# A change to a kernel

A Trainium2 kernel in raw Bass. Each change is traced through the code before it is run; then its result is given, and at the end why.

## The inputs

The reference program's inputs, by name, type and shape:

~~~text
x: float32 [128, 128, 128]
adj: float32 [128, 128, 128]
L0_gnn_epsilon: float32 []
L0_gnn_W1: float32 [128, 512]
L0_gnn_b1: float32 [512]
L0_gnn_rms_weight: float32 [512]
L0_gnn_W2: float32 [512, 128]
L0_gnn_b2: float32 [128]
L0_ffn_gate_w: float32 [128, 16]
L0_ffn_gate_b: float32 [16]
L0_ffn_w1: float32 [16, 128, 256]
L0_ffn_b1: float32 [16, 256]
L0_ffn_w2: float32 [16, 256, 128]
L0_ffn_b2: float32 [16, 128]
L0_ffn_gamma: float32 [128]
L0_ffn_beta: float32 [128]
~~~

## The kernel

This version passes the check below. Parts that the changes do not touch are left out, as marked.

~~~python
import concourse.bass as bass
from concourse import mybir
from contextlib import ExitStack
P = 128
NB = 128
GB = 4
NG = NB // GB
D = 128
H = 512
HC = H // P
E = 16
TOPK = 2
F = 256
FC = F // P
TOK = NB * P
ROW = D + 4
TILE = 256
TH = TILE // P
CAP = TOK + TILE
NT = TOK * TOPK // TILE + E - 1
CAP_T = CAP // TILE
FIRST = 8
CUTS = tuple(range(4, 26, 3))
FULL_AT = 29
NS = len(CUTS) + 2
NQ = NS * E
WROW = F + FC * D + FC
SKIP = 1 << 20
RING = 3
RING2 = 6
LN_EPS = 1e-5
RMS_EPS = 1e-6
def gnn_moe(nc, x, adj_t, eps, w1, b1, rms_w, w2, b2, gate_w, gate_b, w_exp, b2_exp, gamma, beta, out):
    fp32, bf16, i32, u32 = mybir.dt.float32, mybir.dt.bfloat16, mybir.dt.int32, mybir.dt.uint32
    ALU, ACT, AX = mybir.AluOpType, mybir.ActivationFunctionType, mybir.AxisListType
    dispatched = nc.dram_tensor("dispatched", [(E + 1) * CAP, ROW], fp32, kind="Internal").ap()
    combined = nc.dram_tensor("combined", [TOK * TOPK, D], fp32, kind="Internal").ap()
    r_row = nc.dram_tensor("r_row", [RING, GB, P], fp32, kind="Internal").ap()
    b2_split = nc.dram_tensor("b2_split", [3, E * D], bf16, kind="Internal").ap()
    combined_by_node = combined.rearrange("(n b k) d -> n b k d", n=P, k=TOPK)
    ctx = ExitStack()
    with ctx:
        def sb(name, shape, dt=fp32):
            return ctx.enter_context(nc.sbuf_tensor(name, shape, dt))
        def sem(name):
            return ctx.enter_context(nc.semaphore(name))
        def ring_of(name, n):
            return [sem(f"{name}{k}") for k in range(n)]
# ... lines 49 to 52 left out
        before = sb("before", [P, P], bf16)
# ... lines 54 to 68 left out
        ln_eps = sb("ln_eps", [P, 1])
# ... lines 70 to 82 left out
        xs = sb("xs", [P, NB, D])
        adj_sb = sb("adj_sb", [P, RING, GB, P])
        bn = sb("bn", [P, 2, RING, GB, 3])
        msv = sb("msv", [P, RING, GB])
        sd = sb("sd", [P, 3, RING, GB])
        rs = sb("rs", [P, 3, RING, GB])
# ... lines 89 to 122 left out
        first_table = sb("first_table", [1, FIRST, 2], i32)
# ... lines 124 to 128 left out
        table = sb("table", [1, NT, 2], i32)
        pad_row = sb("pad_row", [1, E], i32)
        pad = sb("pad", [P, TH, ROW])
        tin = sb("tin", [P, RING2, TH, ROW])
        wts = sb("wts", [P, RING2, WROW])
        tut = sb("tut", [P, 2, TILE])
        hid = sb("hid", [P, 2, FC, TILE])
        tdest = sb("tdest", [P, RING2, TH], i32)
        share = sb("share", [P, 2, TH, TOPK])
        share_sum = sb("share_sum", [P, 2, TH])
        share_inv = sb("share_inv", [P, 2, TH])
        gate = sb("gate", [P, 2, TH])
        tout = sb("tout", [P, RING2, TH, D])
        moe = sb("moe", [P, RING, GB, TOPK, D])
        n3 = room[:, 0:RING * GB * D].rearrange("p (k j d) -> p k j d", k=RING, j=GB)
        g3 = xn
        o3 = agg[:].rearrange("p k (j d) -> p k j d", d=D)
        bank = [ctx.enter_context(nc.psum_tensor(f"bank{k}", [P, 512], fp32)) for k in range(8)]
        h_ps, agg_ps, out_ps, q_ps, misc_ps = bank[0:4], bank[4], bank[5], bank[6], bank[7]
        tut_ps, hid_ps, exp_ps = bank[0:2], bank[2:4], bank[4:6]
        y_ps = bank[0:RING]
        w1_in = sem("w1_in")
        eps_in = sem("eps_in")
        mid_in = sem("mid_in")
        late_in = sem("late_in")
        made = sem("made")
        ini = sem("ini")
# ... lines 156 to 219 left out
        tin_in = ring_of("tin_in", RING2)
        wts_in = ring_of("wts_in", RING2)
        t_tr = sem("t_tr")
        t_ut = sem("t_ut")
        t_h = sem("t_h")
        t_relu = sem("t_relu")
        t_exp = sem("t_exp")
        t_sum = sem("t_sum")
        t_inv = sem("t_inv")
        t_gate = sem("t_gate")
        t_o = sem("t_o")
        beta_in = sem("beta_in")
        t_out = sem("t_out")
        t_scat = ring_of("t_scat", RING2)
# ... lines 234 to 236 left out
        p_sd = sem("p_sd")
        p_rs = sem("p_rs")
# ... lines 239 to 243 left out
        def count(i, n, per=1, each=RING):
            return per * n if i is None else i * (per * each) + per * n
        def has(i, g, n=NG):
            return i is not None or 0 <= g < n
        def pipeline(eng, step, first, lead, turns, last, each=RING):
            for t in range(first, lead):
                step(None, t)
            with eng.Fori(0, turns) as i:
                for k in range(each):
                    step(i, lead + k)
            for t in range(lead + turns * each, last):
                step(None, t)
        P1 = (-7, 7, (NG - 7 - 7) // RING, NG + 3)
        P2 = (-1, 7, (NB - 2) // RING2, NT + 1)
        P3 = (-2, 7, (NG - 2 - 7) // RING, NG + 3)
        N_MADE = 6
        N_MADE2 = 16
        def pad_rows(r):
            return dispatched[bass.ds(r, TILE), :].rearrange("(p a) w -> p a w", a=TH)
        block = ctx.enter_context(nc.Block())
        @block.sync
        def _(sp):
            sp.dma_start(w1_sb[:], w1).then_inc(w1_in, 16)
            sp.dma_start(b1_sb[:], b1).then_inc(w1_in, 16)
            def step(i, t):
                g = t + 7
                if has(i, g):
                    k = g % RING
                    if g >= RING:
                        sp.wait_ge(bn_done[0], count(i, g - RING + 1))
                    b = count(i, g, GB)
                    sp.dma_start(xs[:, bass.ds(b, GB), :], x[:, bass.ds(b, GB), :]).then_inc(x_in[k], 16)
                g = t + 5
                if has(i, g):
                    k = g % RING
                    if g >= RING:
                        sp.wait_ge(agg_done, count(i, g - RING + 1))
                    sp.dma_start(adj_sb[:, k], adj_t[:, bass.ds(count(i, g, GB), GB), :]).then_inc(adj_in[k], 16)
                g = t + 1
                if has(i, g):
                    k = g % RING
                    sp.wait_ge(rb_out, count(i, g + 1))
                    sp.dma_start(r_row[k], rms_r[:, k, :]).then_inc(r_moved[k], 16)
                    sp.wait_ge(r_moved[k], count(i, g // RING + 1, 16, 1))
                    sp.dma_start(rms_b[:, k], r_row[k].rearrange("j n -> (j n)").partition_broadcast(P))\
                        .then_inc(rb_in[k], 16)
                if i is None and t == -5:
                    sp.dma_start(w2_sb[:], w2).then_inc(mid_in, 16)
            pipeline(sp, step, *P1)
            sp.wait_ge(b2_cut, 1)
            sp.dma_start(b2_split.rearrange("k (e d) -> e k d", d=D), b2e_part[:]).then_inc(b2_moved, 16)
            sp.wait_ge(b2_moved, 16)
            sp.dma_start(b2e[:], b2_split).then_inc(b2_in, 16)
            sp.wait_ge(made2, N_MADE2)
            sp.dma_start(pad_rows(E * CAP), pad[:]).then_inc(padded, 16)
            def tile_step(i, t, entries=table):
                n = t + 4
                if has(i, n, NT):
                    k = n % RING2
                    at = count(i, n, 1, RING2)
                    _, (r, w) = nc.values_load_multi_w_load_instructions(
                        entries[0:1, bass.ds(at, 1), :].rearrange("p t q -> p (t q)"),
                        engines=[mybir.EngineType.SP], min_val=0, max_val=E * CAP)
                    w = nc.s_assert_within(w, 0, (E - 1) * P)
                    if n >= RING2:
                        sp.wait_ge(t_out, count(i, n - RING2 + 1, 1, RING2))
                    sp.dma_start(tin[:, k], dispatched[bass.ds(r, TILE), :].rearrange("(a p) w -> p a w", p=P))\
                        .then_inc(tin_in[k], 16)
                    sp.dma_start(wts[:, k], w_exp[bass.ds(w, P), :]).then_inc(wts_in[k], 16)
            sp.wait_ge(first_done, 1)
            for k in range(RING):
                sp.wait_ge(scattered[k], 16 * GB * TOPK * len(range(k, FULL_AT, RING)))
            for n in range(RING2):
                tile_step(None, n - 4, first_table)
            sp.wait_ge(pad_done, 1)
            _, starts = nc.values_load_multi_w_load_instructions(
                pad_row[0:1, 0:E // 2], engines=[mybir.EngineType.SP], min_val=0, max_val=E * CAP)
            for r in starts:
                sp.dma_start(pad_rows(r), pad[:]).then_inc(padded, 16)
            for n in range(RING2, FIRST):
                tile_step(None, n - 4, first_table)
            sp.wait_ge(padded, 16 * (E + 1))
            sp.wait_ge(table_done, 1)
            for k in range(RING):
                sp.wait_ge(scattered[k], 16 * GB * TOPK * len(range(k, NG, RING)))
            pipeline(sp, tile_step, FIRST - 4, FIRST - 4, (NT - FIRST) // RING2, NT, RING2)
            for k in range(RING2):
                sp.wait_ge(t_scat[k], 16 * TH * len(range(k, NT, RING2)))
            def post_step(i, t):
                g = t + 2
                if has(i, g):
                    k = g % RING
                    if g >= RING:
                        sp.wait_ge(p_y, count(i, g - RING + 1))
                    sp.dma_start(moe[:, k], combined_by_node[:, bass.ds(count(i, g, GB), GB)])\
                        .then_inc(moe_in[k], 16)
                g = t - 3
                if has(i, g):
                    k = g % RING
                    sp.wait_ge(p_o, count(i, g + 1))
                    sp.dma_start(out[:, bass.ds(count(i, g, GB), GB), :], o3[:, k]).then_inc(stored[k], 16)
            pipeline(sp, post_step, *P3)
            for k in range(RING):
                sp.wait_ge(stored[k], 16 * len(range(k, NG, RING)))
        @block.gpsimd
        def _(pool):
            nc.gpsimd.memset(ident[:], 0.0).then_inc(ini, 1)
            nc.gpsimd.memset(ln_eps[:], LN_EPS).then_inc(made, 1)
            nc.gpsimd.memset(ln_eps4[:], 4 * LN_EPS).then_inc(made, 1)
            nc.gpsimd.memset(rms_eps[:], RMS_EPS).then_inc(made, 1)
            nc.gpsimd.memset(ones_f[:], 1.0).then_inc(made, 1)
            pool.wait_ge(ini, 1)
            nc.gpsimd.affine_select(out=ident[:], in_=ident[:], compare_op=ALU.not_equal, fill=1.0, base=0,
                                    pattern=[[-1, P]], channel_multiplier=1).then_inc(made, 1)
            nc.gpsimd.memset(ones_b[:], 1.0).then_inc(made, 1)
            nc.gpsimd.memset(before[:], 1.0).then_inc(ini2, 1)
            nc.gpsimd.memset(rows[:], 0.0).then_inc(ini2, 1)
            nc.gpsimd.memset(pad[:], 0.0).then_inc(ini2, 1)
            nc.gpsimd.memset(carry[:, 0], 0.0).then_inc(made2, 1)
            nc.gpsimd.iota(iota_e[:], pattern=[[1, E]], base=0, channel_multiplier=0).then_inc(made2, 1)
            nc.gpsimd.iota(base_i[:], pattern=[[CAP, E]], base=0, channel_multiplier=0).then_inc(made2, 1)
            nc.gpsimd.iota(iota_ti[:], pattern=[[P, 2]], base=0, channel_multiplier=1).then_inc(made2, 1)
            pool.wait_ge(ini2, 3)
            nc.gpsimd.affine_select(out=before[:], in_=before[:], compare_op=ALU.is_gt, fill=0.0, base=0,
                                    pattern=[[1, P]], channel_multiplier=-1).then_inc(made2, 1)
            for values, full, back in ((cap_t[:], CAP_T, (1 - E) * CAP_T), (jump[:, 1], 1, 1 - E)):
                nc.gpsimd.memset(values[:, :, 0:E - 1], float(full)).then_inc(made2, 1)
                nc.gpsimd.memset(values[:, 0:NS - 1, E - 1:E], float(back)).then_inc(made2, 1)
                nc.gpsimd.memset(values[:, NS - 1:NS, E - 1:E], float(full)).then_inc(made2, 1)
            for k in range(RING):
                nc.gpsimd.iota(rows[:, k, :, :, D:D + 1].bitcast(i32).rearrange("p b c o -> p (b c) o"),
                               pattern=[[1, GB * TOPK], [1, 1]], base=(k - RING) * GB * TOPK,
                               channel_multiplier=NB * TOPK).then_inc(made2, 1)
            nc.gpsimd.iota(pad[:, :, D:D + 1].bitcast(i32), pattern=[[0, TH], [0, 1]], base=SKIP,
                           channel_multiplier=0).then_inc(made2, 1)
            nc.gpsimd.memset(hot[:], 0.0).then_inc(made2, 1)
            pool.wait_ge(made2, N_MADE2)
            def step(i, t):
                g = t - 3
                if has(i, g):
                    k = g % RING
                    pool.wait_ge(slot_done, count(i, g + 1))
                    pool.wait_ge(dest_done, count(i, g + 1))
                    pool.wait_ge(gap_done, count(i, g + 1))
                    pool.nop(nofuse=True)
                    for n in range(GB * TOPK):
                        nc.gpsimd.indirect_dma_start(
                            dispatched, bass.IndirectOffsetOnAxis(slot_i[:, k, n:n + 1], 0),
                            rows[:, k, n // TOPK, n % TOPK, :], None).then_inc(scattered[k], 16)
            pipeline(pool, step, *P1)
            def tile_step(i, t):
                n = t - 1
                if has(i, n, NT):
                    k = n % RING2
                    pool.wait_ge(t_out, count(i, n + 1, 1, RING2))
                    pool.nop(nofuse=True)
                    for a in range(TH):
                        nc.gpsimd.indirect_dma_start(
                            combined, bass.IndirectOffsetOnAxis(tdest[:, k, a:a + 1], 0),
                            tout[:, k, a, :], None, bounds_check=TOK * TOPK - 1, oob_is_err=False)\
                            .then_inc(t_scat[k], 16)
            pipeline(pool, tile_step, *P2, RING2)
        @block.tensor
        def _(pe):
            pe.wait_ge(w1_in, 32)
            pe.wait_ge(made, N_MADE)
            for c in range(HC):
                last = nc.tensor.transpose(h_ps[0][:, c * P:(c + 1) * P], w1_sb[:, c * P:(c + 1) * P], ident[:])
            last.then_inc(gram_tr, 1)
            pe.wait_ge(gram_ev, 3)
            for c in range(HC):
                nc.tensor.matmul(h_ps[1][:, 0:D], w1t_sb[:, c, :], w1t_sb[:, c, :],
                                 start=(c == 0), stop=(c == HC - 1))
            for c in range(HC):
# ... lines 418 to 422 left out
            def step(i, t):
                def hidden(c):
                    if t >= 1:
                        pe.wait_ge(z_done, count(i, HC * (t - 1) + c + 1, 1, RING * HC))
                    nc.tensor.matmul(h_ps[c][:, :], w1_sb[:, c * P:(c + 1) * P], agg[:, t % RING],
                                     start=True, stop=True).then_inc(h_done, 1)
                def out_layer(g, graphs):
                    for j in graphs:
                        for c in range(HC):
                            last = nc.tensor.matmul(out_ps[:, j * D:(j + 1) * D],
                                                    work[:, g % RING, c, j * P:(j + 1) * P], w2_sb[:, c, :],
                                                    start=(c == 0), stop=(c == HC - 1))
                    return last
# ... lines 436 to 467 left out
                if has(i, g):
                    k = g % RING
                    pe.wait_ge(rs_done[2], count(i, g + 1))
                    if has(i, g + 1):
                        pe.wait_ge(agg_out, count(i, g + 2))
                    nc.tensor.transpose(agg_ps[0:GB, 0:P], rs[:, 2, k, :], ident[:]).then_inc(rb_done, 1)
                g = t + 2
                if has(i, g):
# ... lines 476 to 525 left out
                if i is None and t == NG - 1:
                    pe.wait_ge(hist_done, NS - 1)
                    pe.wait_ge(ms_out, NG)
                    for j in range(GB):
                        last = nc.tensor.matmul(q_ps[:, 0:(NS - 1) * E].rearrange("p (s e) -> p s e", e=E), ones_b[:],
                                                hist[:, :, j, :], start=(j == 0), stop=(j == GB - 1))
                    last.then_inc(past_done, 1)
            pipeline(pe, step, *P1)
            pe.wait_ge(carry_done, NG)
            pe.wait_ge(slote_done, NG)
            pe.wait_ge(ms_out, NG)
            for j in range(GB):
                last = nc.tensor.matmul(misc_ps[:, 0:E], ones_b[:], carry[:, NG % RING, j, :],
                                        start=(j == 0), stop=(j == GB - 1))
            last.then_inc(tot_done, 1)
            pe.wait_ge(cols_done, 1)
            for q in range(2):
                for half in range(2):
                    last = nc.tensor.transpose(q_ps[0:1, (2 * q + half) * P:(2 * q + half + 1) * P],
                                               t_c[:, q, half:half + 1], ident[:])
            last.then_inc(rows_done, 1)
            def tile_step(i, t):
                n = t - 1
                if has(i, n, NT):
                    e = pe.value_load(table[0:1, bass.ds(count(i, n, 1, RING2), 1), 1], min_val=0,
                                      max_val=(E - 1) * D)
                n = t + 1
                if has(i, n, NT):
                    k = n % RING2
                    pe.wait_ge(tin_in[k], count(i, n // RING2 + 1, 16, 1))
                    if n >= 2:
                        pe.wait_ge(t_ut, count(i, n - 1, 1, RING2))
                    for a in range(TH):
                        last = nc.tensor.transpose(tut_ps[n % 2][:, a * P:(a + 1) * P], tin[:, k, a, 0:D],
                                                   ident[:])
                    last.then_inc(t_tr, 1)
                n = t
                if has(i, n, NT):
                    k = n % RING2
                    pe.wait_ge(wts_in[k], count(i, n // RING2 + 1, 16, 1))
                    pe.wait_ge(t_ut, count(i, n + 1, 1, RING2))
                    if n >= 2:
                        pe.wait_ge(t_relu, count(i, n - 1, 1, RING2))
                    for c in range(FC):
                        last = nc.tensor.matmul(hid_ps[n % 2][:, c * TILE:(c + 1) * TILE],
                                                wts[:, k, c * P:(c + 1) * P], tut[:, n % 2, :],
                                                start=True, stop=True)
                    last.then_inc(t_h, 1)
                n = t - 1
                if has(i, n, NT):
                    k = n % RING2
                    pe.wait_ge(t_relu, count(i, n + 1, 1, RING2))
                    if n >= 2:
                        pe.wait_ge(t_out, count(i, n - 1, 1, RING2))
                    nc.tensor.matmul(exp_ps[n % 2][:, 0:TH * D].rearrange("p (a d) -> p a d", d=D), ones_b[0:3, :],
                                     b2e[0:3, bass.ds(e, D)].unsqueeze(1).broadcast_to([3, TH, D]),
                                     start=True, stop=False)
                    for a in range(TH):
                        for c in range(FC):
                            last = nc.tensor.matmul(exp_ps[n % 2][:, a * D:(a + 1) * D],
                                                    hid[:, n % 2, c, a * P:(a + 1) * P],
                                                    wts[:, k, F + c * D:F + (c + 1) * D],
                                                    start=False, stop=(a == TH - 1 and c == FC - 1))
                    last.then_inc(t_o, 1)
            pe.wait_ge(x1_done, NG)
            pe.wait_ge(table_done, 1)
            pe.wait_ge(b2_in, 16)
            pipeline(pe, tile_step, *P2, RING2)
            def post_step(i, t):
                g = t
                if has(i, g):
                    k = g % RING
                    pe.wait_ge(moe_in[k], count(i, g // RING + 1, 16, 1))
                    if g >= RING:
                        pe.wait_ge(p_n, count(i, g - RING + 1))
                    nc.tensor.matmul(y_ps[k][:, :], ident[:], moe[:, k, :, 0, :], start=True, stop=False)
                    nc.tensor.matmul(y_ps[k][:, :], ident[:], moe[:, k, :, 1, :], start=False, stop=True)\
                        .then_inc(p_y, 1)
            pipeline(pe, post_step, *P3)
        @block.scalar
        def _(act):
            act.dma_start(eps_sb[:], eps.partition_broadcast(P)).then_inc(eps_in, 16)
            act.dma_start(rms_sb[:], rms_w).then_inc(eps_in, 16)
            act.dma_start(gw_sb[:], gate_w).then_inc(mid_in, 16)
            act.dma_start(b2_sb[:], b2.partition_broadcast(P)).then_inc(mid_in, 16)
# ... lines 611 to 616 left out
            def step(i, t):
                g = t + 3
                if has(i, g):
                    act.wait_ge(bn_done[0], count(i, g + 1))
                    nc.scalar.activation(sd[:, 0, g % RING, :], bn[:, 0, g % RING, :, 2], ACT.Sqrt,
                                         bias=ln_eps[:, 0:1], scale=1.0 / D).then_inc(sd_done[0], 1)
                g = t - 2
                if has(i, g):
                    act.wait_ge(bn_done[1], count(i, g + 1))
                    nc.scalar.activation(sd[:, 1, g % RING, :], bn[:, 1, g % RING, :, 2], ACT.Sqrt,
                                         bias=ln_eps4[:, 0:1], scale=4.0 / D).then_inc(sd_done[1], 1)
                g = t + 1
                if has(i, g):
                    act.wait_ge(ms_out, count(i, g + 1))
                    nc.scalar.activation(sd[:, 2, g % RING, :], msv[:, g % RING], ACT.Sqrt, bias=rms_eps[:, 0:1],
                                         scale=1.0 / H).then_inc(sd_done[2], 1)
                g = t + 2
                if has(i, g):
# ... lines 635 to 675 left out
                if has(i, g):
                    for c in range(HC):
                        act.wait_ge(z_done, count(i, HC * g + c + 1, 1, RING * HC))
                        z = work[:, g % RING, c, :]
                        nc.scalar.activation(z, z, ACT.Silu, scale=rms_sb[:, c:c + 1]).then_inc(s_done, 1)
            pipeline(act, step, *P1)
            act.wait_ge(pad_done, 1)
            _, starts = nc.values_load_multi_w_load_instructions(
                pad_row[0:1, E // 2:E], engines=[mybir.EngineType.Activation], min_val=0, max_val=E * CAP)
            for r in starts:
                act.dma_start(pad_rows(r), pad[:]).then_inc(padded, 16)
            def tile_step(i, t):
                n = t
                if has(i, n, NT):
                    k = n % RING2
                    if n >= 2:
                        act.wait_ge(t_o, count(i, n - 1, 1, RING2))
                    act.wait_ge(t_h, count(i, n + 1, 1, RING2))
                    for c in range(FC):
                        last = nc.scalar.activation(
                            hid[:, n % 2, c, :], hid_ps[n % 2][:, c * TILE:(c + 1) * TILE], ACT.Relu,
                            bias=wts[:, k, F + FC * D + c:F + FC * D + c + 1], scale=2.0)
                    last.then_inc(t_relu, 1)
                    if n >= 2:
                        act.wait_ge(t_gate, count(i, n - 1, 1, RING2))
                    nc.scalar.activation(share[:, n % 2], tin[:, k, :, D + 1:D + 1 + TOPK], ACT.Exp)\
                        .then_inc(t_exp, 1)
            pipeline(act, tile_step, *P2, RING2)
            def post_step(i, t):
                g = t - 1
                if has(i, g):
                    k = g % RING
                    if g >= RING:
                        act.wait_ge(p_g, count(i, g - RING + 1))
                    act.wait_ge(p_nb, count(i, g + 1))
                    act.nop(nofuse=True)
                    for j in range(GB):
                        last = nc.scalar.activation(n3[:, k, j, :], y_ps[k][:, j * D:(j + 1) * D], ACT.Identity,
                                                    bias=nb[:, 0, k, j:j + 1], scale=rs[:, 0, k, j:j + 1])
                    last.then_inc(p_n, 1)
                g = t
                if has(i, g):
                    k = g % RING
                    act.wait_ge(p_bn, count(i, g + 1))
                    nc.scalar.activation(sd[:, 0, k, :], bn[:, 0, k, :, 2], ACT.Sqrt, bias=ln_eps[:, 0:1],
                                         scale=1.0 / D)\
                        .then_inc(p_sd, 1)
            pipeline(act, post_step, *P3)
        @block.vector
        def _(dve):
            n = [0]
            def link(ins):
                n[0] += 1
                ins.then_inc(tab, 1)
                dve.wait_ge(tab, n[0])
            def setup_gram():
# ... lines 732 to 737 left out
                dve.wait_ge(eps_in, 32)
                nc.vector.tensor_scalar(eps_ident[:], ident[:], eps_sb[:, 0:1], None, ALU.mult)\
                    .then_inc(eps_made, 1)
                dve.wait_ge(gram_mm, 1)
                nc.vector.tensor_copy(gram[:], h_ps[1][:, 0:D]).then_inc(gram_out, 1)
                nc.vector.tensor_scalar(cross[:], h_ps[2][:, 0:1], 2.0, None, ALU.mult).then_inc(gram_out, 1)
                nc.vector.tensor_copy(b1_norm[:], h_ps[3][:, 0:1]).then_inc(gram_out, 1)
                dve.wait_ge(eps_made, 1)
                dve.wait_ge(gram_out, 3)
            def setup_out():
                dve.wait_ge(mid_in, 16 * 4)
                nc.vector.tensor_scalar(gw2_sb[:], gw_sb[:], 2.0, None, ALU.mult).then_inc(gw2_made, 1)
            def setup_tiles():
                dve.wait_ge(made2, N_MADE2)
                dve.wait_ge(late_in, 16 * 3)
                link(nc.vector.tensor_copy(base_e[:], base_i[:]))
                link(nc.vector.tensor_copy(iota_t[:], iota_ti[:]))
                link(nc.vector.tensor_copy(iota_ef[:], iota_e[:]))
                link(nc.vector.tensor_copy(b2e_part[:, 0], b2e_sb[:]))
                link(nc.vector.tensor_tensor(b2e_rest[:, 0], b2e_sb[:], b2e_part[:, 0], ALU.subtract))
                link(nc.vector.tensor_copy(b2e_part[:, 1], b2e_rest[:, 0]))
                link(nc.vector.tensor_tensor(b2e_rest[:, 1], b2e_rest[:, 0], b2e_part[:, 1], ALU.subtract))
                nc.vector.tensor_copy(b2e_part[:, 2], b2e_rest[:, 1]).then_inc(b2_cut, 1)
            def tiles_of(totals, s, n, more):
                link(nc.vector.tensor_scalar(nt_i[:, 0, s:s + n, :], totals, float(more), None, ALU.add))
                link(nc.vector.tensor_single_scalar(nt_i[:, 1, s:s + n, :], nt_i[:, 0, s:s + n, :],
                                                    TILE.bit_length() - 1, op=ALU.arith_shift_right))
            def running_sum(s, n):
                for step in range(4):
                    a, b = run[:, step % 2, s:s + n, :], run[:, (step + 1) % 2, s:s + n, :]
                    link(nc.vector.tensor_tensor(b[:, :, E // 2:], a[:, :, E // 2:],
                                                 a[:, :, E // 2 - (1 << step):E // 2 + E - (1 << step)], ALU.add))
            flat = lambda a: a.rearrange("p s e -> p (s e)")
            def segments(s, n):
                link(nc.vector.tensor_tensor(run[:, 0, s:s + n, E // 2:], upto_t[:, s + 1:s + 1 + n, :],
                                             upto_t[:, s:s + n, :], ALU.subtract))
                running_sum(s, n)
                link(nc.vector.tensor_tensor(end_t[:, s:s + n, :], run[:, 0, s:s + n, E // 2:],
                                             sum_t[:, s:s + n].unsqueeze(2).broadcast_to([P, n, E]), ALU.add))
                link(nc.vector.tensor_tensor(flat(jump[:, 0, s:s + n]), flat(upto_t[:])[:, s * E + 1:(s + n) * E + 1],
                                             flat(upto_t[:])[:, (s + 1) * E:(s + n + 1) * E], ALU.subtract))
                link(nc.vector.tensor_tensor(jump[:, 0, s:s + n], jump[:, 0, s:s + n], cap_t[:, s:s + n], ALU.add))
# ... lines 780 to 806 left out
            def pair_statistics(ln, k, q, rows_of_two):
                return nc.vector.bn_stats(bn[:, ln, k, 2 * q:2 * q + 2, :].rearrange("p j s -> p (j s)"),
                                          rows_of_two.rearrange("p j d -> p d j"))
            def statistics(ln, i, g):
                for q in range(GB // 2):
                    last = pair_statistics(ln, g % RING, q, xs[:, bass.ds(count(i, g, GB) + 2 * q, 2), :])
                last.then_inc(bn_done[ln], 1)
            def scales(kind, i, g):
                k = g % RING
                dve.wait_ge(sd_done[kind], count(i, g + 1))
                nc.vector.reciprocal(rs[:, kind, k], sd[:, kind, k]).then_inc(rs_done[kind], 1)
            def offset(ln, i, g):
                k = g % RING
                dve.wait_ge(rs_done[ln], count(i, g + 1))
                nc.vector.scalar_tensor_tensor(out=nb[:, ln, k], in0=bn[:, ln, k, :, 1], scalar=-1.0,
                                               in1=rs[:, ln, k], op0=ALU.mult, op1=ALU.mult)\
                    .then_inc(nb_done[ln], 1)
# ... lines 824 to 964 left out
            link(nc.vector.tensor_tensor(t_r[:], t_s[:, 0], iota_t[:], ALU.add))
            link(nc.vector.tensor_scalar(t_c[:, 0], t_r[:], float(TILE), float(E * CAP), ALU.mult, ALU.min))
            nc.vector.tensor_scalar(t_c[:, 1], t_s[:, 1], float(E - 1), float(P), ALU.min, ALU.mult)\
                .then_inc(cols_done, 1)
            dve.wait_ge(rows_done, 1)
            nc.vector.tensor_copy(table[:].rearrange("p t q -> p q t"), q_ps[0:1, :].rearrange("p (q t) -> p q t", q=2)[:, :, 0:NT])\
                .then_inc(table_done, 1)
            dve.wait_ge(u_done, NG)
            def tile_step(i, t):
                n = t + 1
                if has(i, n, NT):
                    dve.wait_ge(t_tr, count(i, n + 1, 1, RING2))
                    if n >= 2:
                        dve.wait_ge(t_h, count(i, n - 1, 1, RING2))
                    nc.vector.tensor_copy(tut[:, n % 2, :], tut_ps[n % 2][:, 0:TILE]).then_inc(t_ut, 1)
                n = t - 1
                if has(i, n, NT):
                    k = n % RING2
                    dve.wait_ge(t_exp, count(i, n + 1, 1, RING2))
                    nc.vector.tensor_tensor(share_sum[:, n % 2], share[:, n % 2, :, 0], share[:, n % 2, :, 1],
                                            ALU.add).then_inc(t_sum, 1)
                    dve.wait_ge(t_sum, count(i, n + 1, 1, RING2))
                    nc.vector.reciprocal(share_inv[:, n % 2], share_sum[:, n % 2]).then_inc(t_inv, 1)
                b = t - 7
                if has(i, b, NB):
                    row = xs[:, bass.ds(count(i, b, 1, RING2), 1), :].rearrange("p o d -> p (o d)")
                    nc.vector.tensor_tensor(row, row, beta_sb[:], ALU.add).then_inc(beta_in, 1)
                if has(i, n, NT):
                    dve.wait_ge(t_inv, count(i, n + 1, 1, RING2))
                    nc.vector.tensor_tensor(gate[:, n % 2], share[:, n % 2, :, 0], share_inv[:, n % 2], ALU.mult)\
                        .then_inc(t_gate, 1)
                    if n >= RING2:
                        dve.wait_ge(t_scat[k], count(i, n // RING2, 16 * TH, 1))
                    nc.vector.tensor_copy(tdest[:, k], tin[:, k, :, D:D + 1].bitcast(i32)
                                          .rearrange("p a o -> p (a o)"))
                    dve.wait_ge(t_o, count(i, n + 1, 1, RING2))
                    dve.wait_ge(t_gate, count(i, n + 1, 1, RING2))
                    for a in range(TH):
                        last = nc.vector.scalar_tensor_tensor(
                            out=tout[:, k, a, :], in0=exp_ps[n % 2][:, a * D:(a + 1) * D],
                            scalar=gate[:, n % 2, a:a + 1], in1=tin[:, k, a, 0:D], op0=ALU.mult, op1=ALU.add)
                    last.then_inc(t_out, 1)
            pipeline(dve, tile_step, *P2, RING2)
            dve.wait_ge(beta_in, NB)
            def post_step(i, t):
                g = t - 1
                if has(i, g):
                    k = g % RING
                    dve.wait_ge(p_sd, count(i, g + 1))
                    nc.vector.reciprocal(rs[:, 0, k], sd[:, 0, k, :]).then_inc(p_rs, 1)
                g = t - 1
                if has(i, g):
                    k = g % RING
                    dve.wait_ge(p_rs, count(i, g + 1))
                    nc.vector.scalar_tensor_tensor(out=nb[:, 0, k], in0=bn[:, 0, k, :, 1], scalar=-1.0,
                                                   in1=rs[:, 0, k], op0=ALU.mult, op1=ALU.mult)\
                        .then_inc(p_nb, 1)
                g = t
                if has(i, g):
                    k = g % RING
                    dve.wait_ge(p_y, count(i, g + 1))
                    dve.nop(nofuse=True)
                    for q in range(GB // 2):
                        last = pair_statistics(0, k, q, y_ps[k][:, 2 * q * D:2 * (q + 1) * D]
                                               .rearrange("p (j d) -> p j d", j=2))
                    last.then_inc(p_bn, 1)
                g = t - 2
                if has(i, g):
                    k = g % RING
                    dve.wait_ge(p_n, count(i, g + 1))
                    nc.vector.tensor_tensor(g3[:, k], n3[:, k],
                                            gamma_sb[:, :].unsqueeze(1).broadcast_to([P, GB, D]), ALU.mult)\
                        .then_inc(p_g, 1)
                g = t - 2
                if has(i, g):
                    k = g % RING
                    if g >= RING:
                        dve.wait_ge(stored[k], count(i, g // RING, 16, 1))
                    dve.wait_ge(p_g, count(i, g + 1))
                    nc.vector.tensor_tensor(o3[:, k], g3[:, k], xs[:, bass.ds(count(i, g, GB), GB), :], ALU.add)\
                        .then_inc(p_o, 1)
            pipeline(dve, post_step, *P3)
def kernel(**inputs):
    import numpy as np
    import concourse.bacc as bacc
    from concourse.bass_utils import run_bass_kernel_spmd
    a = {k: np.asarray(v) for k, v in inputs.items()}
    col = lambda v, n: np.ascontiguousarray(v.reshape(n, P).T)
    w_exp = np.concatenate([
        a["L0_ffn_w1"],
        a["L0_ffn_w2"].reshape(E, FC, P, D).transpose(0, 2, 1, 3).reshape(E, P, FC * D),
        a["L0_ffn_b1"].reshape(E, FC, P).transpose(0, 2, 1),
    ], axis=2).reshape(E * P, WROW)
    arrays = {
        "x": a["x"].transpose(1, 0, 2),
        "adj_t": a["adj"].transpose(2, 0, 1),
        "eps": a["L0_gnn_epsilon"].reshape(1),
        "w1": a["L0_gnn_W1"], "b1": col(a["L0_gnn_b1"], HC), "rms_w": col(a["L0_gnn_rms_weight"], HC),
        "w2": a["L0_gnn_W2"].reshape(HC, P, D).transpose(1, 0, 2), "b2": a["L0_gnn_b2"],
        "gate_w": a["L0_ffn_gate_w"], "gate_b": a["L0_ffn_gate_b"],
        "w_exp": w_exp, "b2_exp": a["L0_ffn_b2"], "gamma": a["L0_ffn_gamma"], "beta": a["L0_ffn_beta"],
    }
    arrays = {k: np.ascontiguousarray(v) for k, v in arrays.items()}
    nc = bacc.Bacc("TRN2", target_bir_lowering=False, num_devices=1)
    args = [nc.dram_tensor(f"in_{k}", v.shape, mybir.dt.from_np(v.dtype), kind="ExternalInput").ap()
            for k, v in arrays.items()]
    out = nc.dram_tensor("out_0", (P, NB, D), mybir.dt.float32, kind="ExternalOutput").ap()
    gnn_moe(nc, *args, out)
    r = run_bass_kernel_spmd(nc, [{f"in_{k}": v for k, v in arrays.items()}], core_ids=[0])
    return np.ascontiguousarray(r.results[0]["out_0"].transpose(1, 0, 2))
~~~

## The check

Each version is built for the chip and then run in the instruction-level simulator with its race detector on. The run must end, and the outputs must be finite and agree with the reference within bounds. A version can fail by a data race, a semaphore race, a deadlock, NaN or inf, wrong values, a read of memory that it has not written, or a refusal by the build. The simulator fills memory that was never written with NaN and refuses most reads of bytes that still belong to an earlier tile.

## Change 1, to the kernel above

~~~diff
--- before.py
+++ after.py
@@ -17,17 +17,20 @@
 TILE = 256
 TH = TILE // P
 CAP = TOK + TILE
+RING = 3
+RING2 = 6
 NT = TOK * TOPK // TILE + E - 1
 CAP_T = CAP // TILE
 FIRST = 8
 CUTS = tuple(range(4, 26, 3))
 FULL_AT = 29
 NS = len(CUTS) + 2
+MIX_FROM = 43
+MIX_TURNS = 5
+MIXED = RING * (3 + MIX_TURNS)
 NQ = NS * E
 WROW = F + FC * D + FC
 SKIP = 1 << 20
-RING = 3
-RING2 = 6
 LN_EPS = 1e-5
 RMS_EPS = 1e-6
 def gnn_moe(nc, x, adj_t, eps, w1, b1, rms_w, w2, b2, gate_w, gate_b, w_exp, b2_exp, gamma, beta, out):
@@ -145,8 +148,8 @@
         o3 = agg[:].rearrange("p k (j d) -> p k j d", d=D)
         bank = [ctx.enter_context(nc.psum_tensor(f"bank{k}", [P, 512], fp32)) for k in range(8)]
         h_ps, agg_ps, out_ps, q_ps, misc_ps = bank[0:4], bank[4], bank[5], bank[6], bank[7]
-        tut_ps, hid_ps, exp_ps = bank[0:2], bank[2:4], bank[4:6]
-        y_ps = bank[0:RING]
+        tut_ps, hid_ps, exp_ps = (bank[0][:, 0:TILE], bank[0][:, TILE:]), bank[2:4], bank[4:6]
+        y_ps = (bank[1], bank[6], bank[7])
         w1_in = sem("w1_in")
         eps_in = sem("eps_in")
         mid_in = sem("mid_in")
@@ -255,7 +258,23 @@
                 step(None, t)
         P1 = (-7, 7, (NG - 7 - 7) // RING, NG + 3)
         P2 = (-1, 7, (NB - 2) // RING2, NT + 1)
-        P3 = (-2, 7, (NG - 2 - 7) // RING, NG + 3)
+        def tiles_and_groups(eng, tile_step, post_step, first):
+            def mixed(i, t, g):
+                for k in range(RING * GB):
+                    tile_step(i, t + k, 2)
+                    if k % GB == GB - 1:
+                        post_step(i, g + k // GB)
+            pipeline(eng, tile_step, first, 7, (MIX_FROM - 7) // RING2, MIX_FROM, RING2)
+            span = RING * GB
+            mixed(None, MIX_FROM, -2)
+            mixed(None, MIX_FROM + span, RING - 2)
+            with eng.Fori(0, MIX_TURNS) as i:
+                mixed(i, MIX_FROM + 2 * span, 2 * RING - 2)
+            mixed(None, MIX_FROM + (2 + MIX_TURNS) * span, (2 + MIX_TURNS) * RING - 2)
+            for t in range(MIX_FROM + (3 + MIX_TURNS) * span, NT + 1):
+                tile_step(None, t)
+            for t in range(MIXED - 2, NG + 3):
+                post_step(None, t)
         N_MADE = 6
         N_MADE2 = 16
         def pad_rows(r):
@@ -296,17 +315,17 @@
             sp.dma_start(b2e[:], b2_split).then_inc(b2_in, 16)
             sp.wait_ge(made2, N_MADE2)
             sp.dma_start(pad_rows(E * CAP), pad[:]).then_inc(padded, 16)
-            def tile_step(i, t, entries=table):
+            def tile_step(i, t, m=1, entries=table):
                 n = t + 4
                 if has(i, n, NT):
                     k = n % RING2
-                    at = count(i, n, 1, RING2)
+                    at = count(i, n, 1, RING2 * m)
                     _, (r, w) = nc.values_load_multi_w_load_instructions(
                         entries[0:1, bass.ds(at, 1), :].rearrange("p t q -> p (t q)"),
                         engines=[mybir.EngineType.SP], min_val=0, max_val=E * CAP)
                     w = nc.s_assert_within(w, 0, (E - 1) * P)
                     if n >= RING2:
-                        sp.wait_ge(t_out, count(i, n - RING2 + 1, 1, RING2))
+                        sp.wait_ge(t_out, count(i, n - RING2 + 1, 1, RING2 * m))
                     sp.dma_start(tin[:, k], dispatched[bass.ds(r, TILE), :].rearrange("(a p) w -> p a w", p=P))\
                         .then_inc(tin_in[k], 16)
                     sp.dma_start(wts[:, k], w_exp[bass.ds(w, P), :]).then_inc(wts_in[k], 16)
@@ -314,27 +333,30 @@
             for k in range(RING):
                 sp.wait_ge(scattered[k], 16 * GB * TOPK * len(range(k, FULL_AT, RING)))
             for n in range(RING2):
-                tile_step(None, n - 4, first_table)
+                tile_step(None, n - 4, entries=first_table)
             sp.wait_ge(pad_done, 1)
             _, starts = nc.values_load_multi_w_load_instructions(
                 pad_row[0:1, 0:E // 2], engines=[mybir.EngineType.SP], min_val=0, max_val=E * CAP)
             for r in starts:
                 sp.dma_start(pad_rows(r), pad[:]).then_inc(padded, 16)
             for n in range(RING2, FIRST):
-                tile_step(None, n - 4, first_table)
+                tile_step(None, n - 4, entries=first_table)
             sp.wait_ge(padded, 16 * (E + 1))
             sp.wait_ge(table_done, 1)
             for k in range(RING):
                 sp.wait_ge(scattered[k], 16 * GB * TOPK * len(range(k, NG, RING)))
-            pipeline(sp, tile_step, FIRST - 4, FIRST - 4, (NT - FIRST) // RING2, NT, RING2)
-            for k in range(RING2):
-                sp.wait_ge(t_scat[k], 16 * TH * len(range(k, NT, RING2)))
             def post_step(i, t):
                 g = t + 2
                 if has(i, g):
                     k = g % RING
                     if g >= RING:
                         sp.wait_ge(p_y, count(i, g - RING + 1))
+                    if i is None and g == MIXED:
+                        for q in range(RING2):
+                            sp.wait_ge(t_scat[q], 16 * TH * len(range(q, NT, RING2)))
+                    elif g < MIXED:
+                        tiles = GB * (g // RING * RING + CUTS[0]) + E - 1 + FIRST
+                        sp.wait_ge(t_out, count(i, tiles + RING2, 1, RING * GB))
                     sp.dma_start(moe[:, k], combined_by_node[:, bass.ds(count(i, g, GB), GB)])\
                         .then_inc(moe_in[k], 16)
                 g = t - 3
@@ -342,7 +364,7 @@
                     k = g % RING
                     sp.wait_ge(p_o, count(i, g + 1))
                     sp.dma_start(out[:, bass.ds(count(i, g, GB), GB), :], o3[:, k]).then_inc(stored[k], 16)
-            pipeline(sp, post_step, *P3)
+            tiles_and_groups(sp, tile_step, post_step, FIRST - 4)
             for k in range(RING):
                 sp.wait_ge(stored[k], 16 * len(range(k, NG, RING)))
         @block.gpsimd
@@ -391,11 +413,11 @@
                             dispatched, bass.IndirectOffsetOnAxis(slot_i[:, k, n:n + 1], 0),
                             rows[:, k, n // TOPK, n % TOPK, :], None).then_inc(scattered[k], 16)
             pipeline(pool, step, *P1)
-            def tile_step(i, t):
+            def tile_step(i, t, m=1):
                 n = t - 1
                 if has(i, n, NT):
                     k = n % RING2
-                    pool.wait_ge(t_out, count(i, n + 1, 1, RING2))
+                    pool.wait_ge(t_out, count(i, n + 1, 1, RING2 * m))
                     pool.nop(nofuse=True)
                     for a in range(TH):
                         nc.gpsimd.indirect_dma_start(
@@ -544,17 +566,17 @@
                     last = nc.tensor.transpose(q_ps[0:1, (2 * q + half) * P:(2 * q + half + 1) * P],
                                                t_c[:, q, half:half + 1], ident[:])
             last.then_inc(rows_done, 1)
-            def tile_step(i, t):
+            def tile_step(i, t, m=1):
                 n = t - 1
                 if has(i, n, NT):
-                    e = pe.value_load(table[0:1, bass.ds(count(i, n, 1, RING2), 1), 1], min_val=0,
+                    e = pe.value_load(table[0:1, bass.ds(count(i, n, 1, RING2 * m), 1), 1], min_val=0,
                                       max_val=(E - 1) * D)
                 n = t + 1
                 if has(i, n, NT):
                     k = n % RING2
-                    pe.wait_ge(tin_in[k], count(i, n // RING2 + 1, 16, 1))
+                    pe.wait_ge(tin_in[k], count(i, n // RING2 + 1, 16, m))
                     if n >= 2:
-                        pe.wait_ge(t_ut, count(i, n - 1, 1, RING2))
+                        pe.wait_ge(t_ut, count(i, n - 1, 1, RING2 * m))
                     for a in range(TH):
                         last = nc.tensor.transpose(tut_ps[n % 2][:, a * P:(a + 1) * P], tin[:, k, a, 0:D],
                                                    ident[:])
@@ -562,10 +584,10 @@
                 n = t
                 if has(i, n, NT):
                     k = n % RING2
-                    pe.wait_ge(wts_in[k], count(i, n // RING2 + 1, 16, 1))
-                    pe.wait_ge(t_ut, count(i, n + 1, 1, RING2))
+                    pe.wait_ge(wts_in[k], count(i, n // RING2 + 1, 16, m))
+                    pe.wait_ge(t_ut, count(i, n + 1, 1, RING2 * m))
                     if n >= 2:
-                        pe.wait_ge(t_relu, count(i, n - 1, 1, RING2))
+                        pe.wait_ge(t_relu, count(i, n - 1, 1, RING2 * m))
                     for c in range(FC):
                         last = nc.tensor.matmul(hid_ps[n % 2][:, c * TILE:(c + 1) * TILE],
                                                 wts[:, k, c * P:(c + 1) * P], tut[:, n % 2, :],
@@ -574,9 +596,9 @@
                 n = t - 1
                 if has(i, n, NT):
                     k = n % RING2
-                    pe.wait_ge(t_relu, count(i, n + 1, 1, RING2))
+                    pe.wait_ge(t_relu, count(i, n + 1, 1, RING2 * m))
                     if n >= 2:
-                        pe.wait_ge(t_out, count(i, n - 1, 1, RING2))
+                        pe.wait_ge(t_out, count(i, n - 1, 1, RING2 * m))
                     nc.tensor.matmul(exp_ps[n % 2][:, 0:TH * D].rearrange("p (a d) -> p a d", d=D), ones_b[0:3, :],
                                      b2e[0:3, bass.ds(e, D)].unsqueeze(1).broadcast_to([3, TH, D]),
                                      start=True, stop=False)
@@ -590,7 +612,6 @@
             pe.wait_ge(x1_done, NG)
             pe.wait_ge(table_done, 1)
             pe.wait_ge(b2_in, 16)
-            pipeline(pe, tile_step, *P2, RING2)
             def post_step(i, t):
                 g = t
                 if has(i, g):
@@ -601,7 +622,7 @@
                     nc.tensor.matmul(y_ps[k][:, :], ident[:], moe[:, k, :, 0, :], start=True, stop=False)
                     nc.tensor.matmul(y_ps[k][:, :], ident[:], moe[:, k, :, 1, :], start=False, stop=True)\
                         .then_inc(p_y, 1)
-            pipeline(pe, post_step, *P3)
+            tiles_and_groups(pe, tile_step, post_step, -1)
         @block.scalar
         def _(act):
             act.dma_start(eps_sb[:], eps.partition_broadcast(P)).then_inc(eps_in, 16)
@@ -684,23 +705,22 @@
                 pad_row[0:1, E // 2:E], engines=[mybir.EngineType.Activation], min_val=0, max_val=E * CAP)
             for r in starts:
                 act.dma_start(pad_rows(r), pad[:]).then_inc(padded, 16)
-            def tile_step(i, t):
+            def tile_step(i, t, m=1):
                 n = t
                 if has(i, n, NT):
                     k = n % RING2
                     if n >= 2:
-                        act.wait_ge(t_o, count(i, n - 1, 1, RING2))
-                    act.wait_ge(t_h, count(i, n + 1, 1, RING2))
+                        act.wait_ge(t_o, count(i, n - 1, 1, RING2 * m))
+                    act.wait_ge(t_h, count(i, n + 1, 1, RING2 * m))
                     for c in range(FC):
                         last = nc.scalar.activation(
                             hid[:, n % 2, c, :], hid_ps[n % 2][:, c * TILE:(c + 1) * TILE], ACT.Relu,
                             bias=wts[:, k, F + FC * D + c:F + FC * D + c + 1], scale=2.0)
                     last.then_inc(t_relu, 1)
                     if n >= 2:
-                        act.wait_ge(t_gate, count(i, n - 1, 1, RING2))
+                        act.wait_ge(t_gate, count(i, n - 1, 1, RING2 * m))
                     nc.scalar.activation(share[:, n % 2], tin[:, k, :, D + 1:D + 1 + TOPK], ACT.Exp)\
                         .then_inc(t_exp, 1)
-            pipeline(act, tile_step, *P2, RING2)
             def post_step(i, t):
                 g = t - 1
                 if has(i, g):
@@ -717,10 +737,11 @@
                 if has(i, g):
                     k = g % RING
                     act.wait_ge(p_bn, count(i, g + 1))
-                    nc.scalar.activation(sd[:, 0, k, :], bn[:, 0, k, :, 2], ACT.Sqrt, bias=ln_eps[:, 0:1],
-                                         scale=1.0 / D)\
-                        .then_inc(p_sd, 1)
-            pipeline(act, post_step, *P3)
+                    nc.scalar.activation(sd[:, 0, k, :], bn[:, 0, k, :, 2], ACT.Ln, bias=ln_eps[:, 0:1],
+                                         scale=1.0 / D).then_inc(p_sd, 1)
+                    act.wait_ge(p_sd, count(i, g + 1))
+                    nc.scalar.activation(rs[:, 0, k, :], sd[:, 0, k, :], ACT.Exp, scale=-0.5).then_inc(p_rs, 1)
+            tiles_and_groups(act, tile_step, post_step, -1)
         @block.vector
         def _(dve):
             n = [0]
@@ -970,48 +991,41 @@
             nc.vector.tensor_copy(table[:].rearrange("p t q -> p q t"), q_ps[0:1, :].rearrange("p (q t) -> p q t", q=2)[:, :, 0:NT])\
                 .then_inc(table_done, 1)
             dve.wait_ge(u_done, NG)
-            def tile_step(i, t):
+            def tile_step(i, t, m=1):
                 n = t + 1
                 if has(i, n, NT):
-                    dve.wait_ge(t_tr, count(i, n + 1, 1, RING2))
+                    dve.wait_ge(t_tr, count(i, n + 1, 1, RING2 * m))
                     if n >= 2:
-                        dve.wait_ge(t_h, count(i, n - 1, 1, RING2))
+                        dve.wait_ge(t_h, count(i, n - 1, 1, RING2 * m))
                     nc.vector.tensor_copy(tut[:, n % 2, :], tut_ps[n % 2][:, 0:TILE]).then_inc(t_ut, 1)
                 n = t - 1
                 if has(i, n, NT):
                     k = n % RING2
-                    dve.wait_ge(t_exp, count(i, n + 1, 1, RING2))
+                    dve.wait_ge(t_exp, count(i, n + 1, 1, RING2 * m))
                     nc.vector.tensor_tensor(share_sum[:, n % 2], share[:, n % 2, :, 0], share[:, n % 2, :, 1],
                                             ALU.add).then_inc(t_sum, 1)
-                    dve.wait_ge(t_sum, count(i, n + 1, 1, RING2))
+                    dve.wait_ge(t_sum, count(i, n + 1, 1, RING2 * m))
                     nc.vector.reciprocal(share_inv[:, n % 2], share_sum[:, n % 2]).then_inc(t_inv, 1)
                 b = t - 7
                 if has(i, b, NB):
-                    row = xs[:, bass.ds(count(i, b, 1, RING2), 1), :].rearrange("p o d -> p (o d)")
+                    row = xs[:, bass.ds(count(i, b, 1, RING2 * m), 1), :].rearrange("p o d -> p (o d)")
                     nc.vector.tensor_tensor(row, row, beta_sb[:], ALU.add).then_inc(beta_in, 1)
                 if has(i, n, NT):
-                    dve.wait_ge(t_inv, count(i, n + 1, 1, RING2))
+                    dve.wait_ge(t_inv, count(i, n + 1, 1, RING2 * m))
                     nc.vector.tensor_tensor(gate[:, n % 2], share[:, n % 2, :, 0], share_inv[:, n % 2], ALU.mult)\
                         .then_inc(t_gate, 1)
                     if n >= RING2:
-                        dve.wait_ge(t_scat[k], count(i, n // RING2, 16 * TH, 1))
+                        dve.wait_ge(t_scat[k], count(i, n // RING2, 16 * TH, m))
                     nc.vector.tensor_copy(tdest[:, k], tin[:, k, :, D:D + 1].bitcast(i32)
                                           .rearrange("p a o -> p (a o)"))
-                    dve.wait_ge(t_o, count(i, n + 1, 1, RING2))
-                    dve.wait_ge(t_gate, count(i, n + 1, 1, RING2))
+                    dve.wait_ge(t_o, count(i, n + 1, 1, RING2 * m))
+                    dve.wait_ge(t_gate, count(i, n + 1, 1, RING2 * m))
                     for a in range(TH):
                         last = nc.vector.scalar_tensor_tensor(
                             out=tout[:, k, a, :], in0=exp_ps[n % 2][:, a * D:(a + 1) * D],
                             scalar=gate[:, n % 2, a:a + 1], in1=tin[:, k, a, 0:D], op0=ALU.mult, op1=ALU.add)
                     last.then_inc(t_out, 1)
-            pipeline(dve, tile_step, *P2, RING2)
-            dve.wait_ge(beta_in, NB)
             def post_step(i, t):
-                g = t - 1
-                if has(i, g):
-                    k = g % RING
-                    dve.wait_ge(p_sd, count(i, g + 1))
-                    nc.vector.reciprocal(rs[:, 0, k], sd[:, 0, k, :]).then_inc(p_rs, 1)
                 g = t - 1
                 if has(i, g):
                     k = g % RING
@@ -1041,9 +1055,10 @@
                     if g >= RING:
                         dve.wait_ge(stored[k], count(i, g // RING, 16, 1))
                     dve.wait_ge(p_g, count(i, g + 1))
+                    dve.wait_ge(beta_in, count(i, g + 1, GB))
                     nc.vector.tensor_tensor(o3[:, k], g3[:, k], xs[:, bass.ds(count(i, g, GB), GB), :], ALU.add)\
                         .then_inc(p_o, 1)
-            pipeline(dve, post_step, *P3)
+            tiles_and_groups(dve, tile_step, post_step, -1)
 def kernel(**inputs):
     import numpy as np
     import concourse.bacc as bacc
~~~

### Trace

1. Hunks in order.
- Constants: `RING`, `RING2` move up; `MIX_FROM` = 43, `MIX_TURNS` = 5, `MIXED` = 24. NT = 143, NG = 32.
- PSUM: `tut_ps` becomes the two halves of `bank[0]` (columns 0:256, 256:512); `y_ps` becomes banks 1, 6, 7.
- `P3` gives way to `tiles_and_groups`: 12 tile steps and 3 post steps per span.
- SP: `tile_step` gains `m`; the full `t_scat` wait moves to g = 24; earlier groups wait on `t_out` before reading `combined`.
- Pool: `m` parameter, default 1; still runs `P2`.
- PE, ACT, DVE: counts scaled by `m`; combined schedule.
- ACT: Sqrt replaced by Ln into `sd`, Exp into `rs`, raising `p_sd`, `p_rs`.
- DVE: reciprocal removed; `beta_in` wait becomes per group.

2. Schedule. The first `pipeline` runs t = first..6, then 6 turns of 6, up to t = 42. Mixed spans begin at t = 43, 55, then loop 67 + 12i (i = 0..4, to 126), then 127..138, then tiles 139..143. Post steps run t = -2..21 in the spans and 22..34 after them. In the loop, a tile count advances 12 per turn (`RING2 * m`), a per-slot DMA count 32 (`16, m`), `t_scat[k]` 64, a post count 3. 12 is a multiple of 6 and of 2, so slots `n % RING2` and `n % 2` stay static. In the loop the smallest post g is 4 - 3 = 1 on SP and the largest is 6 + 2 + 12 = 20, so `has` returning true there is right. The counts agree.

3. `bank[0]` shared between PE and DVE. PE at step t writes, for n = t + 1:
`pe.wait_ge(tin_in[k], ...)`, `pe.wait_ge(t_ut, count(i, n - 1, ...))`, `nc.tensor.transpose(tut_ps[n % 2][:, a * P:(a + 1) * P], ...)`, then `t_tr`.
DVE at step t reads, for n = t + 1:
`dve.wait_ge(t_tr, n + 1)`, `tensor_copy(tut[:, n % 2, :], tut_ps[n % 2][:, 0:TILE]).then_inc(t_ut, 1)`.
`t_ut` reaches n - 1 when the copy of tile n - 2 is done. That frees the half the transposes overwrite, but says nothing of the copy of tile n - 1, which now reads the other half of the same bank.

4. First trips. PE t = -1: transposes of tile 0 into bank 0, columns 0:256; `t_tr` = 1. The n = t and n = t - 1 parts do not exist at t = -1. PE t = 0: waits only `tin_in[1]` ≥ 16 (n = 1, so no `t_ut` wait), then transposes tile 1 into bank 0, columns 256:512. DVE t = -1: waits `t_tr` ≥ 1, copies columns 0:256 of bank 0, all 128 partitions. Does any wait stand between the DVE read of tile 0 and the PE write of tile 1? PE's `pe.wait_ge(t_ut, n + 1)` for n = 0 comes after the transposes of tile 1 in program order. DVE's copy needs only `t_tr` ≥ 1, not 2. Tile 1's input was issued by SP in the `first_table` loop long before, so PE proceeds at once. The two are unordered and in fact start together.

5. Middle and last trips. PE t = 70 (loop, i = 0): transposes of tile 71 wait `t_ut` ≥ 70, i.e. the copy of tile 69. Earlier PE waits give no more: step 69's hidden matmul waited `t_ut` ≥ 70 as well; `t_relu` ≥ 69 and `t_out` ≥ 67 concern older tiles. `t_out` ≥ 67 comes from DVE step 67, whose copy was tile 68. The copy of tile 70 may thus run during the transposes of tile 71. At t = 141 the transposes of tile 142 overlap the copy of tile 141 in the same way. The Trainium skill, page "PSUM — Partial Sum Buffer", states that a TensorE write and a VectorE read on one bank and quadrant collide even at disjoint columns, with an error status and wrong read data, and that the guard must be by bank, not address. Before the change the two halves were banks 0 and 1. This is a bank conflict on every tile.

6. `y_ps` banks. Bank 1 was `h_ps[1]`, bank 6 `q_ps`, bank 7 `misc_ps`. Bank 6's last printed read is the copy into `table`, raising `table_done`, which PE awaits before the tile phase. The first `y_ps` write is at post t = 0, after tile step 54. PE waits `p_n` ≥ g - 2 before reuse; ACT's read waits `p_nb`, which follows `p_rs`, `p_bn`, so DVE's `bn_stats` read of the bank ends before ACT's begins. The last reads of banks 1 and 7 in the first phase lie in left-out lines.

7. `combined` read. For g = 0..2, tiles = 4·(0 + 4) + 15 + 8 = 39, so SP waits `t_out` ≥ 45, tile 44 done. DVE for tile n waits `t_scat[k]` ≥ 32·(n // 6), the scatters of tile n - 6 and earlier in that slot; tiles 39..44 cover all six slots, so tiles 0..38 have landed. In the loop, g = 6 gives tiles = 63, wait 69 + 12i; last static span g = 21..23 gives 123, wait 129. Whether those tiles hold every row of the group depends on the segment tables, which are left out.

8. Deadlock on those waits? SP post t = -2 comes after tile step 46 (tile 50 loaded, `t_out` ≥ 45 already awaited there). Post t = 4 follows tile step 70, which needed `t_out` ≥ 69: equal to the wait. PE post t = 0 needs `moe_in[0]`, issued by SP after step 46. SP's store of g waits `p_o` from DVE post g + 2, one post earlier than SP's post g + 3, and SP runs four tiles ahead: DVE needs tiles up to its step + 1, already loaded. No cycle. At g = 24 SP has issued all tiles, and the `t_scat` totals are reachable.

9. `beta_in`. DVE post t = 2 (g = 0) follows tile step 62 and waits `beta_in` ≥ 4; steps 7..62 gave 56. g = 31 needs 128; b = 127 is at step 134. In the loop b = 60..119 stays below 128. Satisfied on DVE's own stream.

10. ACT's Ln and Exp. `act.wait_ge(p_sd, g + 1)` orders the write of `sd` before the Exp. exp(-0.5·ln(v + eps)) equals the former reciprocal square root. `rs[:, 0, k]` for g overwrites the slot of g - 3: its DVE reader precedes `bn_stats` of g in DVE's post steps, with `p_nb` awaited by ACT at post g - 2; its ACT reader raised `p_n`, which PE awaited before `p_y`, `p_bn` of g. The argument is positive, so no NaN arises.

11. Aliases. `n3`, `g3`, `o3` alias `room`, `xn`, `agg`, first written after tile step 58; the tile steps printed do not use them.

12. Weighing. The bank 0 conflict of steps 4 and 5 arises at the first two tiles, before any post step, and no wait closes it on any schedule. The coverage question of step 7 would show later, if at all. The forecast is a PSUM bank conflict between the transposes of tile 1 and the copy of tile 0.

Verdict before the run: it fails with a data race (chance of passing: 12 in 100).

### Result

The version failed with a data race.

~~~text
PsumBankConflict: PSUM bank conflict (core 0): DVE READ(bank0) and the earlier PE WRITE(bank0) both use PSUM bank 0, partitions 0-31, and nothing orders them: the earlier instruction is PE instruction #1501 and engine DVE is only synchronized with PE instructions through #1499.
Prior Instruction I-4805 :  PE Matmult out=[dt.float32@bank0_set+384:[[512, 128], [1, 128]]] in=[dt.float32@ident_set:[[128, 128], [1, 128]], dt.float32@tin_set+396:[[1584, 128], [1, 128]]] start_tensor_calc=True stop_tensor_calc=True is_transpose=True tile_size=(128, 128) tile_position=(0, 0)  update:S[t_tr]++1
Current Instruction I-10103 : DVE TensorCopy wait:S[t_tr]>=1 out=[dt.float32@tut_set:[[512, 128], [1, 256]]] in=[dt.float32@bank0_set:[[512, 128], [1, 256]]]  update:S[t_ut]++1
~~~

## Trying a fix

Steps 4 and 5 found this fault: PE #1501, writing `bank0_set+384` from `tin_set+396`, is tile 1's second transpose, while DVE's copy is synchronized only through #1499. Here the transposes of tile n are made to wait for the copy of tile n - 1, because the two halves share one bank.

~~~diff
--- before.py
+++ after.py
@@ -576,6 +576,6 @@
                     k = n % RING2
                     pe.wait_ge(tin_in[k], count(i, n // RING2 + 1, 16, m))
-                    if n >= 2:
-                        pe.wait_ge(t_ut, count(i, n - 1, 1, RING2 * m))
+                    if n >= 1:
+                        pe.wait_ge(t_ut, count(i, n, 1, RING2 * m))
                     for a in range(TH):
                         last = nc.tensor.transpose(tut_ps[n % 2][:, a * P:(a + 1) * P], tin[:, k, a, 0:D],
~~~

Each copy waits for its own transposes, and the next transposes now wait for that copy, so `bank[0]` has one user at a time. No cycle arises: the copy of tile t stands in DVE step t - 1 and needs only PE steps up to t - 1. The loop count still advances 12 per turn. What the first fault may have hidden is the coverage of rows read from `combined` and the left-out users of banks 1 and 7; both look sound. Chance of passing: 85 in 100.

The patched version passed the check.

The run confirms the wait as a cure in the simulator; the patched version was not run on a chip. It adds only the order that one shared bank needs, and gives up the overlap of tile n's transposes with the copy of tile n - 1. The forecast's "advances 12 per turn" holds for the mixed loop; the first `pipeline` loop advances 6. Its "both look sound" guessed at left-out lines.

## Why change 1 failed

The rule comes from the message and from the Trainium skill, page "PSUM — Partial Sum Buffer": two engines on one bank and quadrant must be ordered, even at disjoint columns. Overlaps measured on trn2 raised `PSUM_COLLISION` with wrong read data, so a chip is harmed whenever the two overlap (not run). Before the change the same waits were enough, since `tut_ps` was `bank[0:2]` and consecutive tiles used different banks.

The trace in hindsight. Step 4 decided it, naming the reported pair, with the bank rule from step 5. The values of step 5 hold: the output part of PE step 69 has n = 68 and waits `t_relu` ≥ 69 and `t_out` ≥ 67; the latter means tile 66 is done, which is DVE step 67, whose copy was tile 68. Steps 6 and 7 rested in part on left-out lines. The patched version keeps `y_ps` and the `t_out` wait before `combined` unchanged, which settles both doubts for the simulator on these inputs only.

To carry over. When a PSUM double buffer is folded from two banks into two halves of one bank, recount the waits per bank and quadrant: the PE write of tile n and the read of tile n - 1 by another engine must be ordered, here by making the write wait for that read and not only for the read of tile n - 2. This includes the first trips, where the old wait was skipped.
